# A change to a kernel

A Trainium2 kernel in Tile. Each change is traced through the code before it is run; then its result is given, and at the end why.

## The inputs

From the reference program:

~~~python
kernel_name = 'mk_hybrid_d1_jaxref_r4_ea9ce1'
~~~

The reference program's inputs, by name, type and shape:

~~~text
L0_attn_a_x: float32 [4, 1024, 512]
L0_attn_a_in_proj_w: float32 [2192, 512]
L0_attn_a_conv_w: float32 [1152, 4]
L0_attn_a_conv_b: float32 [1152]
L0_attn_a_dt_bias: float32 [16]
L0_attn_a_A_log: float32 [16]
L0_attn_a_D: float32 [16]
L0_attn_a_norm_w: float32 [1024]
L0_attn_a_out_proj_w: float32 [512, 1024]
L0_attn_b_in_proj_w: float32 [512, 2368]
L0_attn_b_conv_w: float32 [1280, 4]
L0_attn_b_conv_b: float32 [1280]
L0_attn_b_A_log: float32 [64]
L0_attn_b_D: float32 [64]
L0_attn_b_dt_bias: float32 [64]
L0_attn_b_norm_w: float32 [1024]
L0_attn_b_out_proj_w: float32 [1024, 512]
L0_ffn_in_gamma: float32 [512]
L0_ffn_in_beta: float32 [512]
L0_ffn_agg_w: float32 [512, 512]
L0_ffn_agg_b: float32 [512]
L0_ffn_pn_gamma: float32 [512]
L0_ffn_pn_beta: float32 [512]
L0_ffn_d1_w: float32 [512, 2048]
L0_ffn_d1_b: float32 [2048]
L0_ffn_d2_w: float32 [2048, 512]
L0_ffn_d2_b: float32 [512]
L0_ffn_bc_w: float32 [512, 512]
L0_ffn_bc_b: float32 [512]
L0_ffn_gate_w: float32 [512, 512]
L0_ffn_gate_b: float32 [512]
L0_ffn_out_gamma: float32 [512]
L0_ffn_out_beta: float32 [512]
~~~

## The kernel

This version passes the check below. Parts that the changes do not touch are left out, as marked.

~~~python
from contextlib import ExitStack
import concourse.bass as bass
import concourse.tile as tile
from concourse import mybir
from concourse.masks import make_identity
from concourse._compat import with_exitstack
F32 = mybir.dt.float32
BF16 = mybir.dt.bfloat16
AF = mybir.ActivationFunctionType
ALU = mybir.AluOpType
PSUM = bass.MemoryType.PSUM
P = 128
GC = 2
GT = GC * P
D = 512
KD = D // P
E = 1024
KE = E // P
FF = 2048
KF = FF // P
TAPS = 4
HIST = TAPS - 1
A_MIN = -200.0
A_SCALE = 2.0**-40
A_LOG_MAX = 88.0
A_ROUND = 1.5 * 2.0**17
MASKED = -(2.0**15)
class Mixer:
    def __init__(self, name, heads, state, c_at, mup_z, mup_conv, eps, norm_after_gate):
        self.name = name
        self.heads = heads
        self.head = E // heads
        self.state = state
        self.mup_z = mup_z
        self.mup_conv = mup_conv
        self.eps = eps
        self.norm_after_gate = norm_after_gate
        self.conv = E + 2 * state
        self.tiles = self.conv // P
        self.z0 = 0
        self.h0 = E
        self.bc0 = 2 * E
        self.dt0 = E + self.conv
        self.cols = self.dt0 + heads
        self.c_tile, self.c_part = c_at
MIX_A = Mixer("a", 16, 64, (KE, 64), 1.0, 1.0, 1e-6, True)
MIX_B = Mixer("b", 64, 128, (KE + 1, 0), 0.25, 0.5, 1e-5, False)
# ... lines 48 to 85 left out
):
    nc = tc.nc
    NB, S, _ = x.shape
    NCH = S // P
    NT = NB * NCH
    const = ctx.enter_context(tc.tile_pool(name="const", bufs=1))
    xp = ctx.enter_context(tc.tile_pool(name="xp", bufs=6, reuse_waits="tile"))
    dr = ctx.enter_context(tc.tile_pool(name="dr", bufs=1, space=bass.MemoryType.DRAM))
    wts = ctx.enter_context(tc.tile_pool(name="wts", bufs=1))
# ... lines 95 to 97 left out
    for part in ("a", "fa", "b"):
        streams.append([dr.tile([P, D], F32, tag=f"x{part}{i}", name=f"x{part}{i}") for i in range(NT)])
    streams.append([out_rows[i] for i in range(NT)])
    def load_x(src, i, name):
        t = xp.tile([P, D], F32, tag="x", name=name)
        nc.sync.dma_start(t, src[i])
        return t
    def load_big(tag, shape, src, name, parts):
        t = wts.tile(shape, F32, tag=tag, name=name)
        v = src.rearrange("(k p) n -> p k n", p=P)
        for i, (k0, k1, n0, n1) in enumerate(parts):
            eng = nc.sync if i % 2 == 0 else nc.gpsimd
            eng.dma_start(t[:, k0:k1, n0:n1], v[:, k0:k1, n0:n1])
        return t
    first_x = [load_x(x_rows, i, f"x_first{i}") for i in range(GC)]
    ident = const.tile([P, P], F32, tag="ident", name="ident")
    make_identity(nc, ident)
    ones = const.tile([P, P], F32, tag="ones", name="ones")
    nc.vector.memset(ones, 1.0)
    le = const.tile([P, P], F32, tag="le", name="le")
# ... lines 118 to 120 left out
    gt = const.tile([P, P], F32, tag="gt", name="gt")
# ... lines 122 to 124 left out
    later = const.tile([P, P], BF16, tag="later", name="later")
    nc.vector.tensor_scalar(later, le, 1.0, -MASKED, ALU.subtract, ALU.mult)
    ident16 = const.tile([P, P], BF16, tag="ident16", name="ident16")
    nc.vector.tensor_copy(ident16, ident)
    neg_half = const.tile([P, 1], F32, tag="neg_half", name="neg_half")
    nc.vector.memset(neg_half, -0.5)
    def rsqrt(v):
        nc.gpsimd.tensor_tensor(v, v, neg_half[: v.shape[0]], ALU.pow)
    def layer_stats(pool, src, eps, tag, name, bufs=None):
        n = src.shape[0]
        st = pool.tile([P, 6], F32, tag=f"st_{tag}", name=f"st_{name}")
        nc.vector.bn_stats(st[:n], src)
        mv = pool.tile([P, 2], F32, tag=f"mv_{tag}", name=f"mv_{name}", bufs=bufs)
        nc.vector.bn_aggr(mv[:n], st[:n])
        nc.vector.tensor_scalar_add(mv[:n, 1:2], mv[:n, 1:2], eps)
        rsqrt(mv[:n, 1:2])
        return mv[:n]
    def normalize(dst, src, mv):
        nc.vector.tensor_scalar(dst, src, mv[:, 0:1], mv[:, 1:2], ALU.subtract, ALU.mult)
    def mixer(m, in_w, conv_w, conv_b, dt_bias, A_log, Dv, norm_w, out_w, src, dst, first):
        NH, HD, N = m.heads, m.head, m.state
        HB = 4
        HT = P // HD
        HALF = NH // 2
        CT = max(HD, 32)
        CG = P // CT
        HC = CT // HD
        HW = 2 * HC - 1
        TS = NH // 16
        HP = max(NH, 32)
        LB = 4
        stack = ExitStack()
        with stack:
            wk = stack.enter_context(tc.tile_pool(name=f"wk_{m.name}", bufs=1, reuse_waits="tile"))
            sm = stack.enter_context(tc.tile_pool(name=f"sm_{m.name}", bufs=2, reuse_waits="tile"))
            p_mm = stack.enter_context(tc.tile_pool(name=f"mm_{m.name}", bufs=3, space=PSUM))
            p_seg = stack.enter_context(tc.tile_pool(name=f"seg_{m.name}", bufs=1, space=PSUM))
            p_y = stack.enter_context(tc.tile_pool(name=f"y_{m.name}", bufs=1, space=PSUM))
            dram = stack.enter_context(tc.tile_pool(name=f"cs_{m.name}", bufs=2, space=bass.MemoryType.DRAM))
            def mm(name):
                return p_mm.tile([P, 512], F32, tag="mm", name=name)
# ... lines 166 to 169 left out
            cw = wk.tile([P, m.tiles, TAPS], F32, tag="cw", name=f"cw_{m.name}")
            nc.sync.dma_start(cw, conv_w)
            cb = wk.tile([P, m.tiles], F32, tag="cb", name=f"cb_{m.name}")
            nc.sync.dma_start(cb, conv_b)
            nw = wk.tile([P, KE], F32, tag="nw", name=f"nw_{m.name}")
            nc.sync.dma_start(nw, norm_w)
            dtb = wk.tile([P, NH], F32, tag="dtb", name=f"dtb_{m.name}")
            nc.sync.dma_start(dtb, dt_bias.partition_broadcast(P))
            Ab = wk.tile([P, NH], F32, tag="Ab", name=f"Ab_{m.name}")
            nc.sync.dma_start(Ab, A_log.partition_broadcast(P))
            Dc = wk.tile([P, KE], F32, tag="Dc", name=f"Dc_{m.name}")
# ... lines 181 to 193 left out
            hdts = [
                wk.tile([P, NH // HC, HW, HD], F32, tag=f"hdt{i}", name=f"hdt_{m.name}_{i}") for i in range(2)
# ... lines 196 to 200 left out
            flags = wk.tile([P, TS + HB + 1], F32, tag="flags", name=f"flags_{m.name}")
# ... lines 202 to 205 left out
            for i in range(2):
                past = wk.tile([P, TS, P], F32, tag=f"past{i}", name=f"past_{m.name}_{i}")
                nc.vector.tensor_scalar_mul(past, pick.unsqueeze(2).to_broadcast([P, TS, P]), -1.0)
                nc.vector.tensor_scalar(past[:, :, 64:], past[:, :, 64:], row8, None, ALU.add)
                upto = wk.tile([P, HB, P], F32, tag=f"upto{i}", name=f"upto_{m.name}_{i}")
                nc.vector.tensor_copy(upto, heads4.unsqueeze(2).to_broadcast([P, HB, P]))
                nc.vector.scalar_tensor_tensor(
                    upto[:, :, :64], row8.unsqueeze(1).to_broadcast([P, HB, 64]), MASKED, upto[:, :, :64], ALU.mult, ALU.add
                )
                pasts.append(past)
                sums.append(upto)
            gc = 0.5 * m.mup_z
            class Group:
                def __init__(self, b, g):
                    self.b, self.g = b, g
                    self.tag = f"{m.name}_{b}_{g}"
                    self.xs = []
                    for c in range(GC):
                        i = b * NCH + g * GC + c
                        self.xs.append(first[i] if i < len(first) else load_x(src, i, f"x_{self.tag}_{c}"))
            def front(f, prev):
                tag = f.tag
                xnT = f.xnT = wk.tile([P, KD, HIST + GT], F32, tag="xnT", name=f"xnT_{tag}", bufs=2)
                if prev is None:
                    nc.gpsimd.memset(xnT[:, :, 0:HIST], 0.0)
                else:
                    nc.gpsimd.tensor_copy(xnT[:, :, 0:HIST], prev.xnT[:, :, GT : GT + HIST])
                mv = sm.tile([P, GC, 2], F32, tag="mv_x", name=f"mv_{tag}")
                for c in range(GC):
                    st = sm.tile([P, 6], F32, tag="st_x", name=f"st_{tag}_{c}")
                    nc.vector.bn_stats(st, f.xs[c])
                    nc.vector.bn_aggr(mv[:, c, :], st)
                    nc.vector.tensor_scalar_add(mv[:, c, 1:2], mv[:, c, 1:2], 1e-5)
                    rsqrt(mv[:, c, 1:2])
                yield 0.0
                xns = []
                for c in range(GC):
                    xn = wk.tile([P, D], F32, tag="xn", name=f"xn_{tag}_{c}", bufs=2)
                    normalize(xn, f.xs[c], mv[:, c, :])
                    xns.append(xn)
                yield 0.0
                for c in range(GC):
                    tp = mm(f"tpx_{tag}_{c}")
                    for k in range(KD):
                        nc.tensor.transpose(tp[:, k * P : (k + 1) * P], xns[c][:, k * P : (k + 1) * P], ident)
                    nc.scalar.copy(
                        xnT[:, :, HIST + c * P : HIST + (c + 1) * P], tp.rearrange("p (k t) -> p k t", k=KD)
                    )
                yield 0.9
                f.Bc = wk.tile([N, GT], F32, tag="Bc", name=f"Bc_{tag}", bufs=2)
                f.Cc = wk.tile([N, GT], F32, tag="Cc", name=f"Cc_{tag}", bufs=2)
                f.hs = []
                us = {}
                def convolve(j):
                    ps = mm(f"pc_{tag}_{j}")
                    for k in range(KD):
                        nc.tensor.matmul(
                            ps[:, : HIST + GT],
                            w_in[:, k, m.h0 + j * P : m.h0 + (j + 1) * P],
                            xnT[:, k, :],
                            start=(k == 0),
                            stop=(k == KD - 1),
                        )
                    u = us[j] = wk.tile([P, GT], F32, tag="u", name=f"u_{tag}_{j}", bufs=3)
                    nc.scalar.activation(
                        u, ps[:, 0:GT], AF.Identity, bias=cb[:, j : j + 1], scale=cw[:, j, 0:1]
                    )
                    for k in range(1, TAPS):
                        nc.vector.scalar_tensor_tensor(
                            u, ps[:, k : k + GT], cw[:, j, k : k + 1], u, ALU.mult, ALU.add
                        )
                def silu(j):
                    u = us.pop(j)
                    th = wk.tile([P, GT], F32, tag="th", name=f"th_{tag}_{j}", bufs=2)
                    nc.scalar.activation(th, u, AF.Tanh)
                    if j >= KE:
                        if j == KE:
                            nc.vector.scalar_tensor_tensor(f.Bc, th[:N], 1.0, u[:N], ALU.add, ALU.mult)
                        if j == m.c_tile:
                            q = slice(m.c_part, m.c_part + N)
                            nc.vector.scalar_tensor_tensor(f.Cc, th[q], 1.0, u[q], ALU.add, ALU.mult)
                        return
                    if j % 2 == 0:
                        f.hs.append(wk.tile([P, 2, GT], F32, tag="h", name=f"h_{tag}_{j}", bufs=8))
                    nc.vector.scalar_tensor_tensor(f.hs[-1][:, j % 2, :], th, 1.0, u, ALU.add, ALU.mult)
                v = sm.tile([P, GC, NH], F32, tag="v", name=f"v_{tag}", bufs=1)
                for c in range(GC):
                    pd = mm(f"pd_{tag}_{c}")
                    for k in range(KD):
                        nc.tensor.matmul(
                            pd[:, :NH],
                            xnT[:, k, HIST + c * P : HIST + (c + 1) * P],
                            w_in[:, k, m.dt0 : m.dt0 + NH],
# ... lines 299 to 301 left out
                    nc.vector.tensor_add(v[:, c, :], pd[:, :NH], dtb)
                dt = f.dt = sm.tile([P, GC, NH], F32, tag="dt", name=f"dt_{tag}")
                nc.vector.tensor_scalar_max(dt, v, 0.0)
                nc.vector.scalar_tensor_tensor(v, dt, -2.0, v, ALU.mult, ALU.add)
                exu = wk.tile([P, 512], F32, tag="t2k", name=f"exu_{tag}", bufs=4)
                ex, u1 = (exu[:, i * GC * NH : (i + 1) * GC * NH].rearrange("p (c h) -> p c h", c=GC) for i in (0, 1))
                nc.scalar.activation(ex, v, AF.Exp)
                yield 2.4
                order = [*range(KE, m.tiles), *range(KE)]
                convolve(order[0])
                nc.vector.tensor_scalar_add(u1, ex, 1.0)
                nc.scalar.activation(v, u1, AF.Ln)
                yield 1.9
                silu(order[0])
                convolve(order[1])
                nc.vector.tensor_add(dt, dt, v)
                nc.vector.tensor_scalar_add(v, u1, -1.0)
                nc.vector.tensor_sub(ex, ex, v)
                nc.vector.reciprocal(u1, u1)
                nc.vector.tensor_mul(ex, ex, u1)
                nc.vector.tensor_add(dt, dt, ex)
                a = f.a = sm.tile([P, GC, NH], F32, tag="a", name=f"a_{tag}")
                nc.vector.tensor_mul(a, dt, Ab.unsqueeze(1).to_broadcast([P, GC, NH]))
                nc.vector.tensor_scalar(a, a, A_MIN * A_SCALE, 1.0 / A_SCALE, ALU.max, ALU.mult)
                parts = wk.tile([P, 512], F32, tag="t2k", name=f"parts_{tag}", bufs=4)
                parts = parts[:, : GC * 2 * HP].rearrange("p (c i h) -> p c i h", c=GC, i=2)
                if HP > NH:
                    nc.gpsimd.memset(parts, 0.0)
                hi, lo = parts[:, :, 0, :NH], parts[:, :, 1, :NH]
                nc.vector.tensor_scalar(hi, a, A_ROUND, A_ROUND, ALU.add, ALU.subtract)
                nc.vector.tensor_sub(lo, a, hi)
                yield 1.9
                silu(order[1])
                convolve(order[2])
                yield 1.9
                silu(order[2])
                pcs = mm(f"pcs_{tag}")
                for c in range(GC):
                    nc.tensor.matmul(
                        pcs[: 2 * HP, c * P : (c + 1) * P],
                        parts[:, c, :, :].rearrange("p i h -> p (i h)"),
                        le,
                        start=True,
                        stop=True,
                    )
                ncs = wk.tile([P, 512], F32, tag="t2k", name=f"ncs_{tag}", bufs=4)
                ncs = ncs[:, :GT].rearrange("p (c l) -> p c l", c=GC)
                nc.scalar.mul(
                    ncs[: 2 * HP], pcs[: 2 * HP, :GT].rearrange("p (c l) -> p c l", c=GC), -1.0
                )
                f.cs = dram.tile([2, NH, GC, P], F32, tag="cs", name=f"csd_{tag}")
                for i in range(2):
                    nc.sync.dma_start(f.cs[i], ncs[i * HP : i * HP + NH])
                yield 0.5
                for n in range(3, len(order)):
                    convolve(order[n])
                    if n > 3:
                        silu(order[n - 1])
                    yield 1.9
                f.zs = []
                ready = lambda: silu(order[-1])
                for r in range(KE // 2):
                    pz = mm(f"pz_{tag}_{r}")
                    for q in range(2):
                        e = 2 * r + q
                        for k in range(KD):
                            nc.tensor.matmul(
                                pz[:, q * GT : (q + 1) * GT],
                                w_in[:, k, m.z0 + e * P : m.z0 + (e + 1) * P],
                                xnT[:, k, HIST:],
                                start=(k == 0),
                                stop=(k == KD - 1),
                            )
                        if q == 0:
                            ready()
                        yield 1.75
                    tz = wk.tile([P, 512], F32, tag="t2k", name=f"tz_{tag}_{r}", bufs=4)
                    nc.scalar.activation(tz, pz, AF.Tanh, scale=gc)
                    z = wk.tile([P, 2, GT], F32, tag="z", name=f"z_{tag}_{r}", bufs=8)
                    f.zs.append(z)
                    def ready(z=z, tz=tz, pz=pz):
                        nc.vector.scalar_tensor_tensor(
                            z.rearrange("p e t -> p (e t)"), tz, 1.0, pz, ALU.add, ALU.mult
                        )
                ready()
                yield 0.0
            def heads_of(ap):
                return ap.rearrange("p (h d) -> p h d", d=HD)
            def over_head(ap, parts, n):
                return ap.unsqueeze(2).to_broadcast([parts, n, HD])
            def packed(t, n):
                return t[:, n, 0::2, :]
            def lay_sums(f, c):
                i = f.b * NCH + f.g * GC + c
                past, upto = pasts[i % 2], sums[i % 2]
                for r in range(4):
                    h0, step = (r // 2 * 8 + r % 2, 2) if CG == 4 else (4 * r, 1)
                    rows = f.cs.rearrange("i (t h) c l -> i t h c l", t=TS)[:, :, h0 : h0 + 3 * step + 1 : step, c, :]
                    for j in range(2):
                        p0 = 32 * r + 16 * j
                        nc.sync.dma_start(upto[p0 : p0 + TS], rows[j])
                        nc.sync.dma_start(past[p0 + 4 : p0 + 8], rows[j].rearrange("t h l -> h t l"))
            state = {"S": None, "tail": iter(())}
            def tail(f, c, sqs):
                i = f.b * NCH + f.g * GC + c
                tag = f"{m.name}_{i}"
                cols = slice(c * P, (c + 1) * P)
                ssq = mm(f"ssq_{tag}")
                for e in range(KE):
                    nc.tensor.matmul(
                        ssq[:, 0:1], sqs[e // 4][:, e % 4, :], ones[:, 0:1], start=(e == 0), stop=(e == KE - 1)
                    )
                rs = sm.tile([P, 1], F32, tag="rs", name=f"rs_{tag}", bufs=1)
                nc.vector.tensor_scalar(rs, ssq[:, 0:1], 1.0 / E, m.eps, ALU.mult, ALU.add)
                rsqrt(rs)
                yield
                pout = mm(f"pout_{tag}")
                for e in range(KE):
                    nc.tensor.matmul(
                        pout, f.hs[e // 2][:, e % 2, cols], w_out[:, e, :], start=(e == 0), stop=(e == KE - 1)
                    )
                    if e == KE // 2 - 1:
                        nc.vector.tensor_scalar_mul(rs, rs, gc)
                        yield
                nc.vector.scalar_tensor_tensor(f.xs[c], pout, rs, f.xs[c], ALU.mult, ALU.add)
                nc.sync.dma_start(dst[i], f.xs[c])
                yield
            def chunk(f, c, following):
                ci = f.g * GC + c
                i = f.b * NCH + ci
                tag = f"{m.name}_{i}"
                cols = slice(c * P, (c + 1) * P)
                begin, end = ci == 0, ci == NCH - 1
                hs, zs, a, Bc, Cc = f.hs, f.zs, f.a, f.Bc, f.Cc
                past, upto = pasts[i % 2], sums[i % 2]
                last = state["tail"]
                hdt = hdts[i % 2]
                for half in range(2):
                    tp = mm(f"tph_{tag}_{half}")
                    for q in range(4):
                        nc.tensor.transpose(tp[:, q * P : (q + 1) * P], hs[half * 2 + q // 2][:, q % 2, cols], ident)
                    n = slice(half * HALF // HC, (half + 1) * HALF // HC)
                    nc.vector.tensor_mul(
                        packed(hdt, n),
                        tp.rearrange("p (n u d) -> p n u d", u=HC, d=HD),
                        f.dt[:, c, half * HALF : (half + 1) * HALF]
                        .rearrange("p (n u) -> p n u", u=HC)
                        .unsqueeze(3)
                        .to_broadcast([P, HALF // HC, HC, HD]),
                    )
                    for r in range(2 * half, 2 * half + 2):
                        nc.gpsimd.tensor_mul(
                            hs[r][:, :, cols],
                            hs[r][:, :, cols],
                            Dc[:, 2 * r : 2 * r + 2].unsqueeze(2).to_broadcast([P, 2, P]),
                        )
                    if half == 0:
                        yield 1.5
                misc = mm(f"misc_{tag}")
                nc.tensor.matmul(misc[:, :P], Bc[:, cols], Cc[:, cols], start=True, stop=True)
                for q, w in enumerate((le, gt, ones)):
                    nc.tensor.matmul(misc[:, P + q * NH : P + (q + 1) * NH], w, a[:, c, :], start=True, stop=True)
                nc.tensor.transpose(misc[:, P + 3 * NH : P + 3 * NH + N], Bc[:, cols], ident[:N, :N])
                Gm = wk.tile([P, P], F32, tag="Gm", name=f"Gm_{tag}", bufs=2)
                nc.vector.tensor_mul(Gm, misc[:, :P], le)
                ea = sm.tile([P, 3, NH], F32, tag="ea", name=f"ea_{tag}", bufs=1)
                nc.scalar.activation(ea, misc[:, P : P + 3 * NH].rearrange("p (q h) -> p q h", q=3), AF.Exp)
                el, er, et = ea[:, 0, :], ea[:, 1, :], ea[:, 2, :]
                Bt = wk.tile([P, N], F32, tag="Bt", name=f"Bt_{tag}")
                nc.scalar.copy(Bt, misc[:, P + 3 * NH : P + 3 * NH + N])
                next(last, None)
                yield 1.5
                def decays(t):
                    sg_ps = p_seg.tile([P, 4, HB, P], F32, tag="seg", name=f"seg_{tag}_{t}")
                    for r in range(4):
                        for q in range(2):
                            at = slice(64 * q, 64 * q + 64)
                            nc.tensor.matmul(
                                sg_ps[at, r, :, at],
                                ident16[at, at],
                                later[at, at].unsqueeze(1).to_broadcast([64, HB, 64]),
                                start=True,
                                stop=False,
                                skip_group_check=True,
                            )
                    for r in range(4):
                        rows = slice(32 * r, 32 * r + 24)
                        nc.tensor.matmul(
                            sg_ps[:, r], past[rows, t, :], upto[rows], start=False, stop=True, skip_group_check=True
                        )
                    Ls = []
                    for r0 in (0, 2):
                        L = wk.tile([P, 2, HB, P], F32, tag="L", name=f"L_{tag}_{t}_{r0}", bufs=LB)
                        nc.scalar.activation(L, sg_ps[:, r0 : r0 + 2], AF.Exp)
                        Ls.append(L)
                    return Ls
                def weigh(Ls):
                    for L in Ls:
                        Lr = L.rearrange("p r h l -> p (r h) l")
                        nc.vector.tensor_mul(Lr, Lr, Gm.unsqueeze(1).to_broadcast([P, 2 * HB, P]))
# ... lines 502 to 518 left out
                def from_state():
                    for half in range(2):
                        hsl = slice(half * 512, (half + 1) * 512)
                        po = mm(f"po_{tag}_{half}")
                        nc.tensor.matmul(po, Cc[:, cols], state["S"][:, hsl], start=True, stop=True)
                        tmp = wk.tile([P, 512], F32, tag="yo", name=f"yo_{tag}_{half}", bufs=2)
                        nc.vector.tensor_mul(
                            heads_of(tmp), heads_of(po), over_head(el[:, half * HALF : (half + 1) * HALF], P, HALF)
                        )
                        tmps.append(tmp)
                def open_y(half):
                    py = p_y.tile([P, 4, P], F32, tag="y", name=f"py_{tag}_{half}")
# ... lines 531 to 542 left out
                def close_y(half, py):
                    sq = wk.tile([P, 4, P], F32, tag="sq", name=f"sq_{tag}_{half}", bufs=4)
                    for r in range(2):
                        yh = hs[half * 2 + r][:, :, cols]
                        nc.vector.tensor_add(yh, py[:, 2 * r : 2 * r + 2, :], yh)
                        sr = sq[:, 2 * r : 2 * r + 2, :]
                        if not m.norm_after_gate:
                            nc.scalar.activation(sr, yh, AF.Square)
                        nc.gpsimd.tensor_mul(yh, yh, zs[half * 2 + r][:, :, cols])
                        if m.norm_after_gate:
                            nc.scalar.activation(sr, yh, AF.Square, scale=gc)
                    sqs.append(sq)
# ... lines 555 to 571 left out
                if not end:
                    hdr = wk.tile([P, E], F32, tag="hdr", name=f"hdr_{tag}")
# ... lines 574 to 578 left out
                    if begin:
                        Sp = wk.tile([N, E], F32, tag="S", name=f"S_{tag}")
# ... lines 581 to 634 left out
            ):
                f = Group(*groups[0])
                for _ in front(f, None):
                    pass
                lay_sums(f, 0)
                coming = Group(*groups[1])
                for n in range(len(groups)):
                    ahead, pieces = coming, iter(())
                    if ahead is not None:
                        pieces = front(ahead, f if ahead.b == f.b else None)
                    coming = Group(*groups[n + 2]) if n + 2 < len(groups) else None
                    due = 0.0
                    for c in range(GC):
                        following = (f, c + 1) if c + 1 < GC else (None if ahead is None else (ahead, 0))
                        for us in chunk(f, c, following):
                            due += us
                            while due > 0.0:
                                piece = next(pieces, None)
                                if piece is None:
                                    break
                                due -= piece
                    for _ in pieces:
                        pass
                    f = ahead
                for _ in state["tail"]:
                    pass
    def ffn(r, src, dst):
        CG = P // 32
        KQ = KF // CG
        stack = ExitStack()
        with stack:
            wk = stack.enter_context(tc.tile_pool(name=f"wk_f{r}", bufs=1, reuse_waits="tile"))
            sm = stack.enter_context(tc.tile_pool(name=f"sm_f{r}", bufs=4, reuse_waits="tile"))
            p_tp = stack.enter_context(tc.tile_pool(name=f"tp_f{r}", bufs=2, space=PSUM))
            p_g = stack.enter_context(tc.tile_pool(name=f"g_f{r}", bufs=2, space=PSUM))
            p_t = stack.enter_context(tc.tile_pool(name=f"t_f{r}", bufs=2, space=PSUM))
            p_c = stack.enter_context(tc.tile_pool(name=f"c_f{r}", bufs=2, space=PSUM))
            def row(src, tag, parts=P):
                t = wk.tile([parts, D], F32, tag=tag, name=f"{tag}_{r}")
                nc.gpsimd.dma_start(t, src.partition_broadcast(parts))
                return t
            def col(src, tag, n):
                t = wk.tile([P, n], F32, tag=tag, name=f"{tag}_{r}")
                nc.sync.dma_start(t, src)
                return t
            gw = wk.tile([P, KD, D], F32, tag="gw", name=f"gw_{r}")
# ... lines 681 to 686 left out
            w_agg = wk.tile([P, KD, D], F32, tag="aggbc", name=f"agg_{r}")
# ... lines 688 to 691 left out
            t = wk.tile([P, KF // 2, D], F32, tag="d2b_w", name=f"d2b_w_{r}")
# ... lines 693 to 695 left out
            def spread(ap):
                return ap.unsqueeze(2).to_broadcast([P, ap.shape[1], NB])
            def zero_columns(tag, n):
                t = wk.tile([P, n, 32], F32, tag=tag, name=f"{tag}_{r}")
                nc.gpsimd.memset(t, 0.0)
                return t
            tnT = zero_columns("tnT", KD)
            hT = zero_columns("hT", KF)
            sums = wk.tile([P, NB], F32, tag="sums", name=f"sums_{r}")
# ... lines 705 to 707 left out
            def to_columns(src, n, name):
                tp = p_c.tile([P, 512], F32, tag="c", name=name)
                for k in range(n):
                    nc.tensor.transpose(
                        tp[:, k * NB : (k + 1) * NB], src[:, k * P : (k + 1) * P], ident[:NB, :NB]
                    )
                return tp[:, : n * NB].rearrange("p (k b) -> p k b", k=n)
            def bank(name):
                return p_t.tile([P, D], F32, tag="t", name=name)
            def split_project(src, weight, name):
# ... lines 718 to 729 left out
                rows = wk.tile([P, D], F32, tag="rows", name=f"rows_{name}", bufs=2)
# ... lines 731 to 734 left out
            xl = wk.tile([NB, D], F32, tag="row", name=f"xl_{r}")
# ... lines 736 to 742 left out
            th = wk.tile([NB, D], F32, tag="thought", name=f"thought_{r}")
# ... lines 744 to 746 left out
            for s in range(4):
                tag = f"{r}_{s}"
                tn = wk.tile([NB, D], F32, tag="row", name=f"tn_{tag}")
# ... lines 750 to 762 left out
                hr = wk.tile([P, D], F32, tag="rows", name=f"hr_{tag}", bufs=2)
                nc.scalar.copy(hr, ps)
                tp = p_c.tile([P, 512], F32, tag="c", name=f"tph_{tag}")
# ... lines 766 to 777 left out
            for i in range(NT):
# ... lines 779 to 781 left out
                nb = sm.tile([P, 1], F32, tag="nb", name=f"nb_{tag}", bufs=NT)
                nc.vector.scalar_tensor_tensor(nb, mv[:, 0:1], -1.0, mv[:, 1:2], ALU.mult, ALU.mult)
                xn = wk.tile([P, D], F32, tag="xn", name=f"xn_f{tag}", bufs=3)
                nc.scalar.activation(xn, xi, AF.Identity, bias=nb, scale=mv[:, 1:2])
                tp = p_tp.tile([P, 512], F32, tag="tp", name=f"tpg_{tag}")
                for k in range(KD):
                    nc.tensor.transpose(tp[:, k * P : (k + 1) * P], xn[:, k * P : (k + 1) * P], ident)
                xnT = wk.tile([P, KD, P], F32, tag="xnT", name=f"xnT_f{tag}", bufs=2)
                nc.scalar.copy(xnT.rearrange("p k t -> p (k t)"), tp)
                ps = p_g.tile([P, 512], F32, tag="g", name=f"g_ps_{tag}")
                for k in range(KD):
                    nc.tensor.matmul(ps, xnT[:, k, :], gw[:, k, :], start=(k == 0), stop=(k == KD - 1))
                sg = wk.tile([P, D], F32, tag="sg", name=f"sg_{tag}", bufs=NT)
# ... lines 795 to 797 left out
            w_bc = wk.tile([P, KD, D], F32, tag="aggbc", name=f"bc_{r}")
            nc.sync.dma_start(w_bc, bc_w.rearrange("(k p) n -> p k n", p=P))
            nc.vector.tensor_scalar_mul(bcb, bcb, 0.5)
            thT = wk.tile([P, KD, NB], F32, tag="thT", name=f"thT_{r}")
            nc.vector.tensor_copy(thT, to_columns(th, KD, f"tpth_{r}"))
            hbc = []
            for b in range(NB):
                rep = wk.tile([P, KD, P], F32, tag="xnT", name=f"rep_{r}_{b}", bufs=2)
# ... lines 806 to 809 left out
                t = wk.tile([P, D], F32, tag=f"hbc{b}", name=f"hbc_{r}_{b}")
                nc.vector.scalar_tensor_tensor(t, ps, 0.5, bcb, ALU.mult, ALU.add)
                hbc.append(t)
            for i in range(NT):
# ... lines 814 to 817 left out
                o = wk.tile([P, D], F32, tag="xn", name=f"o_{tag}", bufs=3)
# ... lines 819 to 829 left out
def _columns(v):
    return v.reshape(-1, P).T
def _taps(w):
    return w.reshape(-1, P, TAPS).transpose(1, 0, 2)
_A, _B, _F = "L0_attn_a_", "L0_attn_b_", "L0_ffn_"
_INS = [
# ... lines 836 to 869 left out
def kernel(**inputs):
# ... lines 871 to 874 left out
    arrays, args = {}, []
    for name, lay in _INS:
# ... lines 877 to 879 left out
        args.append(nc.dram_tensor(f"in_{name}", a.shape, mybir.dt.from_np(a.dtype), kind="ExternalInput").ap())
    shape = inputs[_A + "x"].shape
    args.append(nc.dram_tensor("out_0", shape, F32, kind="ExternalOutput").ap())
# ... lines 883 to 887 left out
~~~

## The check

Each version is built for the chip and then run in the instruction-level simulator with its race detector on. The run must end, and the outputs must be finite and agree with the reference within bounds. A version can fail by a data race, a semaphore race, a deadlock, NaN or inf, wrong values, a read of memory that it has not written, or a refusal by the build. The simulator fills memory that was never written with NaN and refuses most reads of bytes that still belong to an earlier tile. Tile gives a tile its slot at its first write; tiles of one tag take their slots in the order in which the code first writes them, while other ready work may be reordered; a deadlock over slots is found when the kernel is built.

## Change 1, to the kernel above

~~~diff
--- before.py
+++ after.py
@@ -215,21 +215,36 @@
                 pasts.append(past)
                 sums.append(upto)
             gc = 0.5 * m.mup_z
+            small = []
+            def large(*args, **kw):
+                nc.tensor.matmul(*args, **kw)
+                if small:
+                    small.pop(0)()
+            def finish(part):
+                while any(p is part for p, _ in pending):
+                    small.pop(0)()
+            pending = []
+            def defer(part, steps):
+                for n, step in enumerate(steps):
+                    last = n == len(steps) - 1
+                    if last:
+                        pending.append((part, None))
+                    def run(step=step, last=last):
+                        step()
+                        if last:
+                            pending[:] = [p for p in pending if p[0] is not part]
+                    small.append(run)
             class Group:
                 def __init__(self, b, g):
                     self.b, self.g = b, g
                     self.tag = f"{m.name}_{b}_{g}"
                     self.xs = []
+                    self.early = {}
                     for c in range(GC):
                         i = b * NCH + g * GC + c
                         self.xs.append(first[i] if i < len(first) else load_x(src, i, f"x_{self.tag}_{c}"))
-            def front(f, prev):
+            def norm(f, prev):
                 tag = f.tag
-                xnT = f.xnT = wk.tile([P, KD, HIST + GT], F32, tag="xnT", name=f"xnT_{tag}", bufs=2)
-                if prev is None:
-                    nc.gpsimd.memset(xnT[:, :, 0:HIST], 0.0)
-                else:
-                    nc.gpsimd.tensor_copy(xnT[:, :, 0:HIST], prev.xnT[:, :, GT : GT + HIST])
                 mv = sm.tile([P, GC, 2], F32, tag="mv_x", name=f"mv_{tag}")
                 for c in range(GC):
                     st = sm.tile([P, 6], F32, tag="st_x", name=f"st_{tag}_{c}")
@@ -237,21 +252,32 @@
                     nc.vector.bn_aggr(mv[:, c, :], st)
                     nc.vector.tensor_scalar_add(mv[:, c, 1:2], mv[:, c, 1:2], 1e-5)
                     rsqrt(mv[:, c, 1:2])
-                yield 0.0
+                yield
                 xns = []
                 for c in range(GC):
                     xn = wk.tile([P, D], F32, tag="xn", name=f"xn_{tag}_{c}", bufs=2)
                     normalize(xn, f.xs[c], mv[:, c, :])
                     xns.append(xn)
-                yield 0.0
-                for c in range(GC):
-                    tp = mm(f"tpx_{tag}_{c}")
-                    for k in range(KD):
-                        nc.tensor.transpose(tp[:, k * P : (k + 1) * P], xns[c][:, k * P : (k + 1) * P], ident)
-                    nc.scalar.copy(
-                        xnT[:, :, HIST + c * P : HIST + (c + 1) * P], tp.rearrange("p (k t) -> p k t", k=KD)
-                    )
-                yield 0.9
+                yield
+                xnT = f.xnT = wk.tile([P, KD, HIST + GT], F32, tag="xnT", name=f"xnT_{tag}", bufs=3)
+                if prev is None:
+                    nc.gpsimd.memset(xnT[:, :, 0:HIST], 0.0)
+                else:
+                    nc.gpsimd.tensor_copy(xnT[:, :, 0:HIST], prev.xnT[:, :, GT : GT + HIST])
+                def turn(c, k, tps={}):
+                    if k == 0:
+                        tps[c] = mm(f"tpx_{tag}_{c}")
+                    nc.tensor.transpose(tps[c][:, k * P : (k + 1) * P], xns[c][:, k * P : (k + 1) * P], ident)
+                    if k == KD - 1:
+                        nc.scalar.copy(
+                            xnT[:, :, HIST + c * P : HIST + (c + 1) * P], tps[c].rearrange("p (k t) -> p k t", k=KD)
+                        )
+                defer(xnT, [lambda c=c, k=k: turn(c, k) for c in range(GC) for k in range(KD)])
+                yield
+            def front(f, behind):
+                tag = f.tag
+                xnT = f.xnT
+                finish(xnT)
                 f.Bc = wk.tile([N, GT], F32, tag="Bc", name=f"Bc_{tag}", bufs=2)
                 f.Cc = wk.tile([N, GT], F32, tag="Cc", name=f"Cc_{tag}", bufs=2)
                 f.hs = []
@@ -259,7 +285,7 @@
                 def convolve(j):
                     ps = mm(f"pc_{tag}_{j}")
                     for k in range(KD):
-                        nc.tensor.matmul(
+                        large(
                             ps[:, : HIST + GT],
                             w_in[:, k, m.h0 + j * P : m.h0 + (j + 1) * P],
                             xnT[:, k, :],
@@ -289,37 +315,74 @@
                         f.hs.append(wk.tile([P, 2, GT], F32, tag="h", name=f"h_{tag}_{j}", bufs=8))
                     nc.vector.scalar_tensor_tensor(f.hs[-1][:, j % 2, :], th, 1.0, u, ALU.add, ALU.mult)
                 v = sm.tile([P, GC, NH], F32, tag="v", name=f"v_{tag}", bufs=1)
-                for c in range(GC):
-                    pd = mm(f"pd_{tag}_{c}")
+                pds = []
+                def project_dt(c, k):
+                    if k == 0:
+                        pds.append(mm(f"pd_{tag}_{c}"))
+                    nc.tensor.matmul(
+                        pds[c][:, :NH],
+                        xnT[:, k, HIST + c * P : HIST + (c + 1) * P],
+                        w_in[:, k, m.dt0 : m.dt0 + NH],
+                        start=(k == 0),
+                        stop=(k == KD - 1),
+                    )
+                    if k == KD - 1:
+                        nc.vector.tensor_add(v[:, c, :], pds[c][:, :NH], dtb)
+                defer(v, [lambda c=c, k=k: project_dt(c, k) for c in range(GC) for k in range(KD)])
+                f.zs = []
+                held = []
+                def gate(n):
+                    rr, q = divmod(n, 2)
+                    e = n
+                    if q == 0:
+                        held.append([mm(f"pz_{tag}_{rr}"), None, None])
+                    pz = held[-1][0]
                     for k in range(KD):
-                        nc.tensor.matmul(
-                            pd[:, :NH],
-                            xnT[:, k, HIST + c * P : HIST + (c + 1) * P],
-                            w_in[:, k, m.dt0 : m.dt0 + NH],
+                        large(
+                            pz[:, q * GT : (q + 1) * GT],
+                            w_in[:, k, m.z0 + e * P : m.z0 + (e + 1) * P],
+                            xnT[:, k, HIST:],
                             start=(k == 0),
                             stop=(k == KD - 1),
                         )
-                    nc.vector.tensor_add(v[:, c, :], pd[:, :NH], dtb)
+                    if q == 1:
+                        tz = wk.tile([P, 512], F32, tag="t2k", name=f"tz_{tag}_{rr}", bufs=4)
+                        nc.scalar.activation(tz, pz, AF.Tanh, scale=gc)
+                        held[-1][1] = tz
+                def gated():
+                    pz, tz, _ = held.pop(0)
+                    z = wk.tile([P, 2, GT], F32, tag="z", name=f"z_{tag}_{len(f.zs)}", bufs=8)
+                    nc.vector.scalar_tensor_tensor(z.rearrange("p e t -> p (e t)"), tz, 1.0, pz, ALU.add, ALU.mult)
+                    f.zs.append(z)
+                order = [*range(KE, m.tiles), *range(KE)]
+                more = norm(behind, f if behind.b == f.b else None) if behind is not None else iter(())
+                gate(0)
+                yield 1.75
+                convolve(order[0])
+                finish(v)
                 dt = f.dt = sm.tile([P, GC, NH], F32, tag="dt", name=f"dt_{tag}")
                 nc.vector.tensor_scalar_max(dt, v, 0.0)
                 nc.vector.scalar_tensor_tensor(v, dt, -2.0, v, ALU.mult, ALU.add)
                 exu = wk.tile([P, 512], F32, tag="t2k", name=f"exu_{tag}", bufs=4)
                 ex, u1 = (exu[:, i * GC * NH : (i + 1) * GC * NH].rearrange("p (c h) -> p c h", c=GC) for i in (0, 1))
+                yield 1.9
                 nc.scalar.activation(ex, v, AF.Exp)
-                yield 2.4
-                order = [*range(KE, m.tiles), *range(KE)]
-                convolve(order[0])
+                silu(order[0])
+                gate(1)
                 nc.vector.tensor_scalar_add(u1, ex, 1.0)
+                yield 1.75
                 nc.scalar.activation(v, u1, AF.Ln)
-                yield 1.9
-                silu(order[0])
                 convolve(order[1])
+                gated()
                 nc.vector.tensor_add(dt, dt, v)
                 nc.vector.tensor_scalar_add(v, u1, -1.0)
                 nc.vector.tensor_sub(ex, ex, v)
                 nc.vector.reciprocal(u1, u1)
                 nc.vector.tensor_mul(ex, ex, u1)
                 nc.vector.tensor_add(dt, dt, ex)
+                yield 1.9
+                silu(order[1])
+                convolve(order[2])
                 a = f.a = sm.tile([P, GC, NH], F32, tag="a", name=f"a_{tag}")
                 nc.vector.tensor_mul(a, dt, Ab.unsqueeze(1).to_broadcast([P, GC, NH]))
                 nc.vector.tensor_scalar(a, a, A_MIN * A_SCALE, 1.0 / A_SCALE, ALU.max, ALU.mult)
@@ -330,11 +393,12 @@
                 hi, lo = parts[:, :, 0, :NH], parts[:, :, 1, :NH]
                 nc.vector.tensor_scalar(hi, a, A_ROUND, A_ROUND, ALU.add, ALU.subtract)
                 nc.vector.tensor_sub(lo, a, hi)
-                yield 1.9
-                silu(order[1])
-                convolve(order[2])
+                next(more, None)
                 yield 1.9
                 silu(order[2])
+                gate(2)
+                yield 1.75
+                convolve(order[3])
                 pcs = mm(f"pcs_{tag}")
                 for c in range(GC):
                     nc.tensor.matmul(
@@ -352,38 +416,32 @@
                 f.cs = dram.tile([2, NH, GC, P], F32, tag="cs", name=f"csd_{tag}")
                 for i in range(2):
                     nc.sync.dma_start(f.cs[i], ncs[i * HP : i * HP + NH])
-                yield 0.5
-                for n in range(3, len(order)):
+                next(more, None)
+                yield 2.4
+                silu(order[3])
+                gate(3)
+                yield 1.75
+                for n in range(4, len(order)):
                     convolve(order[n])
-                    if n > 3:
+                    if n > 4:
                         silu(order[n - 1])
+                    if n == 4:
+                        gated()
+                    if n == 5:
+                        next(more, None)
                     yield 1.9
-                f.zs = []
-                ready = lambda: silu(order[-1])
-                for r in range(KE // 2):
-                    pz = mm(f"pz_{tag}_{r}")
-                    for q in range(2):
-                        e = 2 * r + q
-                        for k in range(KD):
-                            nc.tensor.matmul(
-                                pz[:, q * GT : (q + 1) * GT],
-                                w_in[:, k, m.z0 + e * P : m.z0 + (e + 1) * P],
-                                xnT[:, k, HIST:],
-                                start=(k == 0),
-                                stop=(k == KD - 1),
-                            )
-                        if q == 0:
-                            ready()
-                        yield 1.75
-                    tz = wk.tile([P, 512], F32, tag="t2k", name=f"tz_{tag}_{r}", bufs=4)
-                    nc.scalar.activation(tz, pz, AF.Tanh, scale=gc)
-                    z = wk.tile([P, 2, GT], F32, tag="z", name=f"z_{tag}_{r}", bufs=8)
-                    f.zs.append(z)
-                    def ready(z=z, tz=tz, pz=pz):
-                        nc.vector.scalar_tensor_tensor(
-                            z.rearrange("p e t -> p (e t)"), tz, 1.0, pz, ALU.add, ALU.mult
-                        )
-                ready()
+                gate(4)
+                silu(order[-1])
+                yield 1.75
+                defer(f, prologue(f, 0))
+                gate(5)
+                yield 1.75
+                gate(6)
+                gated()
+                yield 1.75
+                gate(7)
+                yield 1.75
+                gated()
                 yield 0.0
             def heads_of(ap):
                 return ap.rearrange("p (h d) -> p h d", d=HD)
@@ -406,40 +464,35 @@
                 i = f.b * NCH + f.g * GC + c
                 tag = f"{m.name}_{i}"
                 cols = slice(c * P, (c + 1) * P)
+                pout = mm(f"pout_{tag}")
                 ssq = mm(f"ssq_{tag}")
                 for e in range(KE):
-                    nc.tensor.matmul(
-                        ssq[:, 0:1], sqs[e // 4][:, e % 4, :], ones[:, 0:1], start=(e == 0), stop=(e == KE - 1)
-                    )
+                    on = dict(start=(e == 0), stop=(e == KE - 1))
+                    nc.tensor.matmul(pout, f.hs[e // 2][:, e % 2, cols], w_out[:, e, :], **on)
+                    nc.tensor.matmul(ssq[:, 0:1], sqs[e // 4][:, e % 4, :], ones[:, 0:1], **on)
+                    if e == KE // 2 - 1:
+                        yield
                 rs = sm.tile([P, 1], F32, tag="rs", name=f"rs_{tag}", bufs=1)
                 nc.vector.tensor_scalar(rs, ssq[:, 0:1], 1.0 / E, m.eps, ALU.mult, ALU.add)
                 rsqrt(rs)
                 yield
-                pout = mm(f"pout_{tag}")
-                for e in range(KE):
-                    nc.tensor.matmul(
-                        pout, f.hs[e // 2][:, e % 2, cols], w_out[:, e, :], start=(e == 0), stop=(e == KE - 1)
-                    )
-                    if e == KE // 2 - 1:
-                        nc.vector.tensor_scalar_mul(rs, rs, gc)
-                        yield
+                nc.vector.tensor_scalar_mul(rs, rs, gc)
                 nc.vector.scalar_tensor_tensor(f.xs[c], pout, rs, f.xs[c], ALU.mult, ALU.add)
                 nc.sync.dma_start(dst[i], f.xs[c])
                 yield
-            def chunk(f, c, following):
-                ci = f.g * GC + c
-                i = f.b * NCH + ci
+            def prologue(f, c):
+                i = f.b * NCH + f.g * GC + c
                 tag = f"{m.name}_{i}"
                 cols = slice(c * P, (c + 1) * P)
-                begin, end = ci == 0, ci == NCH - 1
-                hs, zs, a, Bc, Cc = f.hs, f.zs, f.a, f.Bc, f.Cc
-                past, upto = pasts[i % 2], sums[i % 2]
-                last = state["tail"]
                 hdt = hdts[i % 2]
-                for half in range(2):
-                    tp = mm(f"tph_{tag}_{half}")
-                    for q in range(4):
-                        nc.tensor.transpose(tp[:, q * P : (q + 1) * P], hs[half * 2 + q // 2][:, q % 2, cols], ident)
+                got = {}
+                def turn(half, q):
+                    if q == 0:
+                        got["tp"] = mm(f"tph_{tag}_{half}")
+                    tp = got["tp"]
+                    nc.tensor.transpose(tp[:, q * P : (q + 1) * P], f.hs[half * 2 + q // 2][:, q % 2, cols], ident)
+                    if q < 3:
+                        return
                     n = slice(half * HALF // HC, (half + 1) * HALF // HC)
                     nc.vector.tensor_mul(
                         packed(hdt, n),
@@ -451,26 +504,48 @@
                     )
                     for r in range(2 * half, 2 * half + 2):
                         nc.gpsimd.tensor_mul(
-                            hs[r][:, :, cols],
-                            hs[r][:, :, cols],
+                            f.hs[r][:, :, cols],
+                            f.hs[r][:, :, cols],
                             Dc[:, 2 * r : 2 * r + 2].unsqueeze(2).to_broadcast([P, 2, P]),
                         )
-                    if half == 0:
-                        yield 1.5
-                misc = mm(f"misc_{tag}")
-                nc.tensor.matmul(misc[:, :P], Bc[:, cols], Cc[:, cols], start=True, stop=True)
-                for q, w in enumerate((le, gt, ones)):
-                    nc.tensor.matmul(misc[:, P + q * NH : P + (q + 1) * NH], w, a[:, c, :], start=True, stop=True)
-                nc.tensor.transpose(misc[:, P + 3 * NH : P + 3 * NH + N], Bc[:, cols], ident[:N, :N])
-                Gm = wk.tile([P, P], F32, tag="Gm", name=f"Gm_{tag}", bufs=2)
-                nc.vector.tensor_mul(Gm, misc[:, :P], le)
-                ea = sm.tile([P, 3, NH], F32, tag="ea", name=f"ea_{tag}", bufs=1)
-                nc.scalar.activation(ea, misc[:, P : P + 3 * NH].rearrange("p (q h) -> p q h", q=3), AF.Exp)
+                def sums_of(q):
+                    if q == 0:
+                        got["misc"] = mm(f"misc_{tag}")
+                    misc = got["misc"]
+                    if q == 0:
+                        nc.tensor.matmul(misc[:, :P], f.Bc[:, cols], f.Cc[:, cols], start=True, stop=True)
+                    elif q < 4:
+                        w = (le, gt, ones)[q - 1]
+                        nc.tensor.matmul(
+                            misc[:, P + (q - 1) * NH : P + q * NH], w, f.a[:, c, :], start=True, stop=True
+                        )
+                    else:
+                        nc.tensor.transpose(misc[:, P + 3 * NH : P + 3 * NH + N], f.Bc[:, cols], ident[:N, :N])
+                        Gm = wk.tile([P, P], F32, tag="Gm", name=f"Gm_{tag}", bufs=2)
+                        nc.vector.tensor_mul(Gm, misc[:, :P], le)
+                        ea = sm.tile([P, 3, NH], F32, tag="ea", name=f"ea_{tag}", bufs=2)
+                        nc.scalar.activation(ea, misc[:, P : P + 3 * NH].rearrange("p (q h) -> p q h", q=3), AF.Exp)
+                        Bt = wk.tile([P, N], F32, tag="Bt", name=f"Bt_{tag}", bufs=2)
+                        nc.scalar.copy(Bt, misc[:, P + 3 * NH : P + 3 * NH + N])
+                        f.early[c] = Gm, ea, Bt
+                return [lambda q=q: sums_of(q) for q in range(5)] + [
+                    lambda half=half, q=q: turn(half, q) for half in range(2) for q in range(4)
+                ]
+            def chunk(f, c, following):
+                ci = f.g * GC + c
+                i = f.b * NCH + ci
+                tag = f"{m.name}_{i}"
+                cols = slice(c * P, (c + 1) * P)
+                begin, end = ci == 0, ci == NCH - 1
+                hs, zs, a, Bc, Cc = f.hs, f.zs, f.a, f.Bc, f.Cc
+                past, upto = pasts[i % 2], sums[i % 2]
+                last = state["tail"]
+                hdt = hdts[i % 2]
+                finish(f)
+                Gm, ea, Bt = f.early[c]
                 el, er, et = ea[:, 0, :], ea[:, 1, :], ea[:, 2, :]
-                Bt = wk.tile([P, N], F32, tag="Bt", name=f"Bt_{tag}")
-                nc.scalar.copy(Bt, misc[:, P + 3 * NH : P + 3 * NH + N])
-                next(last, None)
-                yield 1.5
+                if c + 1 < GC:
+                    defer(f, prologue(f, c + 1))
                 def decays(t):
                     sg_ps = p_seg.tile([P, 4, HB, P], F32, tag="seg", name=f"seg_{tag}_{t}")
                     for r in range(4):
@@ -633,16 +708,17 @@
                     mybir.EngineType.Pool,
                 }
             ):
-                f = Group(*groups[0])
-                for _ in front(f, None):
+                fs = [Group(*groups[0]), Group(*groups[1])]
+                for _ in norm(fs[0], None):
                     pass
-                lay_sums(f, 0)
-                coming = Group(*groups[1])
+                for _ in front(fs[0], fs[1]):
+                    pass
+                lay_sums(fs[0], 0)
                 for n in range(len(groups)):
-                    ahead, pieces = coming, iter(())
-                    if ahead is not None:
-                        pieces = front(ahead, f if ahead.b == f.b else None)
-                    coming = Group(*groups[n + 2]) if n + 2 < len(groups) else None
+                    if n + 2 < len(groups):
+                        fs.append(Group(*groups[n + 2]))
+                    f, ahead, behind = (fs + [None, None])[n : n + 3]
+                    pieces = front(ahead, behind) if ahead is not None else iter(())
                     due = 0.0
                     for c in range(GC):
                         following = (f, c + 1) if c + 1 < GC else (None if ahead is None else (ahead, 0))
@@ -655,7 +731,6 @@
                                 due -= piece
                     for _ in pieces:
                         pass
-                    f = ahead
                 for _ in state["tail"]:
                     pass
     def ffn(r, src, dst):
~~~

### Trace

1. The diff in order.
 - New `small`, `pending`, `large`, `finish`, `defer`: a Python FIFO of deferred steps. Each `large` matmul pops one.
 - `norm` is split from `front`. `xnT` goes from bufs 2 to 3, and the transposes (`turn`) become deferred, using tag `mm`.
 - `front`: `pd` projections are deferred, and the `pz` gates are spread between convolutions (tags `mm`, `t2k`, `z`).
 - `tail`: `pout` and `ssq` are opened together, with a yield after half of both.
 - `prologue`: `misc` and `tph` become deferred steps. `ea` and `Bt` get 2 buffers. One `next(last, None)` in `chunk` goes away.
 - Driver: list `fs`, and a `behind` group.

2. Do all deferred steps run before their readers? `norm` has three yields, and `next(more, None)` occurs after `lo`, after the `cs` DMA, and at `n == 5`. `order` has m.tiles entries: (1024+128)/128 = 9 for A and 10 for B, so n = 5 occurs. The third call makes `xnT` and defers 8 turns. `finish(xnT)` opens the next `front`, and the first `norm` is exhausted in the driver. `prev.xnT` is complete, since `front(f)` has already run `finish(xnT)` for f. `finish(v)` precedes `tensor_scalar_max(dt, v, 0.0)`, and `finish(f)` precedes `f.early[c]`. Closed.

3. Is every tile index covered by `silu`? silu(order[0]), [1], [2] and [3] are explicit. The loop does silu(order[n-1]) for n > 4, and `silu(order[-1])` follows `gate(4)`. `gated()` is called four times: after convolve(order[1]), at n = 4, after gate(6), and at the end. `held` then has a filled `tz` each time: gates 1, 3, 5 and 7 precede the respective call. Closed.

4. Do prologue writes overwrite data of a chunk still in use? `prologue(f, c+1)` writes `hdts` of the other parity. `prologue(ahead, 0)` has the parity of chunk 0 of f, and it is deferred only after about 28 µs of credited pieces. The yields of `chunk` are partly left out, so this cannot be fully counted, but the front was already spread over both chunks. The in-place `Dc` product follows the fourth transpose of its half and touches only `cols`. `Gm`, `ea` and `Bt` have two slots each. No fault is visible.

5. Legality and accumulation. `misc`, `tp` and `pz` each hold several groups in one bank, run one after another. A start clears bits, not data, by the Trainium skill's PSUM page, and no group reopens after another's start in that bank. `pout` and `ssq` interleave but are separate tiles, one bank each. GpSimd still touches only SBUF.

6. Space. PSUM: 3 banks `mm`, `seg` 4·4·128·4 = 8192 bytes or 4 banks, `y` 1 bank, 8 in all and unchanged. SBUF growth per partition for B, each tile padded to 32 bytes: xnT 4·259·4 = 4144, padded to 4160, ea 3·64·4 = 768, Bt 128·4 = 512, in all 5440 bytes. The full total depends on omitted lines and cannot be formed.

7. Slots of tag `mm`, three of them, before the change. `ssq` received all its matmuls before the yield. `pout` alone crossed a yield with open matmuls. A `pz` waited for `ready()`, called after the next `pz` had its first half. The worst mix was pout + old pz + new pz = 3, exactly the slots.

8. The same count after the change. `gate(0)` opens pz0. Its four `large` calls pop four small steps, in the simplest case `project_dt(0, 0..3)`, which open pd0. After `yield 1.75`, `convolve(order[0])` opens pc0 while pz0 stays open for `gate(1)`, and its first pop opens pd1. So pz0, pc0 and pd1 are live together: 3 with nothing from `tail`. Later, pz2 is still unread when `gate(6)` opens pz3, and popped steps open `misc` or `tph`: again 3.

9. Now `tail`. It opens `pout = mm(...)` and `ssq = mm(...)`, issues half of each, and yields to `chunk`. `ssq` is free only after the `tensor_scalar` at the second call, and `pout` after the `scalar_tensor_tensor` at the third. If `chunk` yields between those calls, the driver runs `next(pieces)`, which traces convolutions and gates with deferred steps. A convolve with one popped step then makes pout, ssq, pc and pd/tpx/tph: 4 tiles for 3 slots. With a pz held it is 5.

10. Is that fatal? The fourth tile's first matmul waits for a slot, whose release needs the second half of `pout`/`ssq`, traced later on TensorE. If the scheduler may lift that ready half ahead, it resolves, for that half depends only on `hs`, `sqs`, `w_out` and `ones`. If TensorE keeps traced order, the wait is a cycle. The group loop stands inside a construct whose argument is a set of engines ending in `mybir.EngineType.Pool`. Its name is left out, but it suggests a rule on order for those engines. The whole `large`/`small` interleaving also suggests that traced order holds. The earlier exact fit of 3 points the same way.

11. Other dependencies of held tiles. pz0's `tz` comes after `exu` in tag `t2k`, which needs both pd tiles, first written later than pz0. pz1's `tz` comes after `ncs`, which needs `pcs`, later than pz1. So held gates rely on later `mm` tiles getting a slot, and pout + ssq + pz already fill all three. This tightens step 10.

12. The removed `next(last, None)`: `tail` still needs three calls. The rest of the calls are in omitted lines, so no verdict rests on them.

13. Weighing. Data order and coverage hold in the printed code. The weak place is tag `mm` with bufs=3 while `pout` and `ssq` stay open across a yield into `front` pieces. The forecast is a slot cycle found at build. It is likely rather than certain, since the ordering construct and the placement of the `next(last, None)` calls are partly unseen.

Verdict before the run: it deadlocks (chance of passing: 37 in 100).

### Result

The version deadlocked.

~~~text
DeadlockException: Deadlock detected!
Tile d1_0_8713 (needed by I-8715, InstDMACopy from kernel.py::110) is waiting for a slot of tag 'w1' of pool 'wts' (bufs=1); all of that tag's slots are held by w_in_a_200.
Tile d2a_0_8718 (needed by I-8719, InstDMACopy from kernel.py::110) is waiting for a slot of tag 'w2' of pool 'wts' (bufs=1); all of that tag's slots are held by w_out_a_219.
Tile x_a_1_2_0_2658 (needed by I-2659, InstDMACopy from kernel.py::103) is waiting for a slot of tag 'x' of pool 'xp' (bufs=6); all of that tag's slots are held by x_a_0_3_0_1071, x_a_0_3_1_1073, x_a_1_0_0_1603, x_a_1_0_1_1605, x_a_1_1_0_2135, x_a_1_1_1_2137.
Tile misc_a_3_1122 (needed by I-1123, InstMatmult from kernel.py::516) is waiting for a slot of tag 'mm' of pool 'mm_a' (bufs=3); all of that tag's slots are held by pout_a_1_1096, pz_a_0_2_0_1120, ssq_a_1_1097.
If the tiles on a line above must be live at the same time, raise bufs= for their tag or give some of them another tag.
  line 958, in kernel: with tile.TileContext(nc) as tc:
~~~

## Trying a fix

Step 9 found it: `pout_a_1` and `ssq_a_1` stay open across the half-way yield, `pz_a_0_2_0` takes the third `mm` slot, and a popped step wants `misc_a_3`. The `w1`, `w2` and `x` lines likely follow. The patch has `tail` hold no bank across a yield, and one at a time.

~~~diff
--- before.py
+++ after.py
@@ -465,16 +465,16 @@
                 tag = f"{m.name}_{i}"
                 cols = slice(c * P, (c + 1) * P)
-                pout = mm(f"pout_{tag}")
                 ssq = mm(f"ssq_{tag}")
                 for e in range(KE):
                     on = dict(start=(e == 0), stop=(e == KE - 1))
-                    nc.tensor.matmul(pout, f.hs[e // 2][:, e % 2, cols], w_out[:, e, :], **on)
                     nc.tensor.matmul(ssq[:, 0:1], sqs[e // 4][:, e % 4, :], ones[:, 0:1], **on)
-                    if e == KE // 2 - 1:
-                        yield
                 rs = sm.tile([P, 1], F32, tag="rs", name=f"rs_{tag}", bufs=1)
                 nc.vector.tensor_scalar(rs, ssq[:, 0:1], 1.0 / E, m.eps, ALU.mult, ALU.add)
                 rsqrt(rs)
                 yield
+                pout = mm(f"pout_{tag}")
+                for e in range(KE):
+                    on = dict(start=(e == 0), stop=(e == KE - 1))
+                    nc.tensor.matmul(pout, f.hs[e // 2][:, e % 2, cols], w_out[:, e, :], **on)
                 nc.vector.tensor_scalar_mul(rs, rs, gc)
                 nc.vector.scalar_tensor_tensor(f.xs[c], pout, rs, f.xs[c], ALU.mult, ALU.add)
~~~

Each `tail` call now opens and reads one bank before yielding. At a yield at most one `pz` and one deferred tile remain, so a single tile such as `ssq`, `pout`, `pc`, `pcs` or `po` is the third; `gate(6)` has two `pz` plus one deferred tile. The output finishes one call earlier, and no space is added. A left-out `mm` tile in `chunk` held across a yield or a `tail` call could still make four, so passing is likely, not certain. Chance of passing: 77 in 100.

The patched version passed the check.

The run bears out the cause; the patched version was not run on a chip. The patch cures the fault. It gives up the pairing of each `pout` matmul with an `ssq` matmul, and the half-way yield. "Each `tail` call now opens and reads one bank" holds for the first two calls; the third opens none. The worry over left-out `mm` tiles was a guess, and no deadlock came of it.

## Why change 1 failed

A slot is freed only after its tile's last access, so where the engines keep traced order, work traced between a tile's opening and its last read can use only the slots that remain. The message shows that the later half of the sums did not run ahead to release them. Before the change `ssq` took all its matmuls before the yield, and no deferred step could open a tile inside a gate.

On a chip. The build stops while the instructions are being ordered, so no program exists and nothing reaches a chip.

The trace in hindsight. The forecast was right. Step 9 decided it by following `pout` and `ssq` across the yield into `front`, and step 11 named the exact holders: "pout + ssq + pz already fill all three". Step 9's own example has a `pc` tile as the third holder; in the run that was `pz_a_0_2_0`, and the fourth tile was `misc_a_3`, opened by a deferred step popped inside `gate(0)`.

Step 7's "alone" holds only within `tail`: before the change a `pz` also crossed a yield between its two halves, which leaves the worst mix of 3 as it is. A detail of step 8 is false: it calls pz2 "still unread" when `gate(6)` opens pz3, but `gate(5)` has already read it for `tz`. Its slot stays held for the last read in `gated()`, so the count of 3 stands. Step 4's 28 fits B (28.25); A gives 26.35.

Step 10 guessed at the construct around the group loop; step 12 rightly rested nothing on the left-out lines. The result settles step 10's doubt: the later half did not get ahead. The patched version passed with `bufs=3` kept, which agrees with a count that includes the deferred tile.

To carry over. When a tile stays in use across a generator's yield, count the tiles of its tag that the interleaved code, deferred steps included, holds at the same time, and compare with `bufs`. If there are more, the extra tile's first write waits, and the build deadlocks when no holder can be released before that write.
